# Rebalancing the set-up of a 16-head attention kernel: ones rows by memset, key segment copies shared with the Pool queue, first-batch work reordered

A Trainium2 kernel in raw Bass, reviewed for correctness before it was run.

## The reference

~~~python
import numpy as np
import jax
import jax.numpy as jnp
def _softmax(x, axis=-1):
    return jax.nn.softmax(x, axis=axis)
def _gelu(x):
    return jax.nn.gelu(x, approximate=True)
def _silu(x):
    return jax.nn.silu(x)
def _sigmoid(x):
    return jax.nn.sigmoid(x)
def _layernorm(x, axis=-1, eps=1e-05):
    m = jnp.mean(x, axis=axis, keepdims=True)
    v = jnp.var(x, axis=axis, keepdims=True)
    return (x - m) / jnp.sqrt(v + eps)
def _scatter_add(tgt, idx, src, axis=0):
    return tgt.at[idx].add(src)
def _segment_sum(src, seg, n):
    return jax.ops.segment_sum(src, seg, n)
kernel_name = 'mk_xattn_ffn_d1_seqx_r8_773ff0'
def setup_inputs(seed: int=0):
    np.random.seed(seed)
    _w = jnp.asarray
    def _rec_inputs():
        import jax
        import jax.numpy as jnp
        _rk = jax.random.key(seed)
        x = -0.0002928 + 1 * jax.random.normal(jax.random.fold_in(_rk, 1), (8, 128, 128), jnp.float32)
        _lenS = 128 - jax.random.randint(jax.random.fold_in(_rk, 7), (8,), 0, max(1, 128 // 4) + 1, jnp.int32)
        _lenS2 = 128 - jax.random.randint(jax.random.fold_in(_rk, 8), (8,), 0, max(1, 128 // 4) + 1, jnp.int32)
        _ctx_1024P = jax.random.normal(jax.random.fold_in(_rk, 11), (8, 16, 128), jnp.float32)
        _ctx_1024c = jax.random.dirichlet(jax.random.fold_in(_rk, 511), 0.3 * jnp.ones((16,), jnp.float32), (8, 128))
        _ctx_1024t = jnp.einsum('bsk,bkd->bsd', _ctx_1024c, _ctx_1024P)
        _ctx_1024t = _ctx_1024t * jax.lax.rsqrt(jnp.mean(jnp.square(_ctx_1024t)) + 1e-12) * 0.953939
        ctx_1024 = -1.39393e-06 + 0.999914 * (_ctx_1024t + 0.3 * jax.random.normal(jax.random.fold_in(_rk, 611), (8, 128, 128), jnp.float32))
        return (x, ctx_1024)
    x, ctx_1024 = _rec_inputs()
    def _L0_xattn_setup():
        import jax, jax.numpy as jnp
        import numpy as np
        D_MODEL = 128
        NUM_HEADS = 16
        D_K = D_MODEL // NUM_HEADS
        key = jax.random.key(seed)
        ks = jax.random.split(key, 11)
        B, S, D = (2, 256, D_MODEL)
        s = 1.0 / np.sqrt(D)
        return {'query': jax.random.normal(ks[0], (B, S, D), jnp.float32), 'key': jax.random.normal(ks[1], (B, S, D), jnp.float32), 'value': jax.random.normal(ks[2], (B, S, D), jnp.float32), 'Wq': jax.random.normal(ks[3], (D, D), jnp.float32) * s, 'bq': jnp.zeros((D,), jnp.float32), 'Wk': jax.random.normal(ks[4], (D, D), jnp.float32) * s, 'bk': jnp.zeros((D,), jnp.float32), 'Wv': jax.random.normal(ks[5], (D, D), jnp.float32) * s, 'bv': jnp.zeros((D,), jnp.float32), 'Wo': jax.random.normal(ks[6], (D, D), jnp.float32) * s, 'bo': jnp.zeros((D,), jnp.float32)}
    _L0_xattn_all = _L0_xattn_setup()
    _L0_xattn_in = {k: v for k, v in _L0_xattn_all.items() if k in ('Wq', 'bq', 'Wk', 'bk', 'Wv', 'bv', 'Wo', 'bo')}
    del _L0_xattn_all
    def _L0_ffn_setup():
        import jax, jax.numpy as jnp
        import numpy as np
        E = 8
        K = 2
        C = 128
        F = 256
        EPS = 1e-05
        key = jax.random.key(seed)
        ks = jax.random.split(key, 6)
        x = jax.random.normal(ks[0], (2, 128, C), dtype=jnp.float32)
        ln_gamma = 1.0 + 0.02 * jax.random.normal(ks[1], (C,), dtype=jnp.float32)
        ln_beta = 0.02 * jax.random.normal(ks[2], (C,), dtype=jnp.float32)
        gate_w = jax.random.normal(ks[3], (E, C), dtype=jnp.float32) / np.sqrt(C)
        w1 = jax.random.normal(ks[4], (E, F, C), dtype=jnp.float32) / np.sqrt(C)
        w2 = jax.random.normal(ks[5], (E, C, F), dtype=jnp.float32) / np.sqrt(F)
        return {'x': x, 'ln_gamma': ln_gamma, 'ln_beta': ln_beta, 'gate_w': gate_w, 'w1': w1, 'w2': w2}
    _L0_ffn_all = _L0_ffn_setup()
    _L0_ffn_in = {k: v for k, v in _L0_ffn_all.items() if k in ('ln_gamma', 'ln_beta', 'gate_w', 'w1', 'w2')}
    del _L0_ffn_all
    return {'x': x, 'ctx_1024': ctx_1024, 'L0_xattn_Wq': _L0_xattn_in['Wq'], 'L0_xattn_bq': _L0_xattn_in['bq'], 'L0_xattn_Wk': _L0_xattn_in['Wk'], 'L0_xattn_bk': _L0_xattn_in['bk'], 'L0_xattn_Wv': _L0_xattn_in['Wv'], 'L0_xattn_bv': _L0_xattn_in['bv'], 'L0_xattn_Wo': _L0_xattn_in['Wo'], 'L0_xattn_bo': _L0_xattn_in['bo'], 'L0_ffn_ln_gamma': _L0_ffn_in['ln_gamma'], 'L0_ffn_ln_beta': _L0_ffn_in['ln_beta'], 'L0_ffn_gate_w': _L0_ffn_in['gate_w'], 'L0_ffn_w1': _L0_ffn_in['w1'], 'L0_ffn_w2': _L0_ffn_in['w2']}
def reference(x, ctx_1024, L0_xattn_Wq, L0_xattn_bq, L0_xattn_Wk, L0_xattn_bk, L0_xattn_Wv, L0_xattn_bv, L0_xattn_Wo, L0_xattn_bo, L0_ffn_ln_gamma, L0_ffn_ln_beta, L0_ffn_gate_w, L0_ffn_w1, L0_ffn_w2):
    import jax
    import jax.numpy as jnp
    def _L0_xattn_ref(query, key, value, Wq, bq, Wk, bk, Wv, bv, Wo, bo):
        import jax, jax.numpy as jnp
        import numpy as np
        D_MODEL = 128
        NUM_HEADS = 16
        D_K = D_MODEL // NUM_HEADS
        B, S, D = query.shape
        H, Dk = (NUM_HEADS, D_K)
        q = (query @ Wq + bq).reshape(B, S, H, Dk).transpose(0, 2, 1, 3)
        k = (key @ Wk + bk).reshape(B, S, H, Dk).transpose(0, 2, 1, 3)
        v = (value @ Wv + bv).reshape(B, S, H, Dk).transpose(0, 2, 1, 3)
        scores = jnp.einsum('bhqd,bhkd->bhqk', q, k) / jnp.sqrt(jnp.float32(Dk))
        attn = jax.nn.softmax(scores, axis=-1)
        out = jnp.einsum('bhqk,bhkd->bhqd', attn, v)
        out = out.transpose(0, 2, 1, 3).reshape(B, S, D)
        return out @ Wo + bo
    def _L0_ffn_ref(x, ln_gamma, ln_beta, gate_w, w1, w2):
        import jax, jax.numpy as jnp
        import numpy as np
        E = 8
        K = 2
        C = 128
        F = 256
        EPS = 1e-05
        B, T, Cc = x.shape
        xf = x.reshape(-1, Cc)
        mu = jnp.mean(xf, axis=-1, keepdims=True)
        var = jnp.var(xf, axis=-1, keepdims=True)
        rn = (xf - mu) * jax.lax.rsqrt(var + EPS) * ln_gamma + ln_beta
        logits = rn @ gate_w.T
        probs = jax.nn.softmax(logits, axis=-1)
        rw, sel = jax.lax.top_k(probs, K)
        comb = jnp.sum(jax.nn.one_hot(sel, E, dtype=xf.dtype) * rw[..., None], axis=1)
        h = jax.nn.gelu(jnp.einsum('nc,efc->enf', xf, w1), approximate=False)
        y = jnp.einsum('enf,ecf->enc', h, w2)
        out = jnp.einsum('enc,ne->nc', y, comb)
        return out.reshape(B, T, Cc)
    x = x + _L0_xattn_ref(_layernorm(x, axis=-1), ctx_1024, ctx_1024, L0_xattn_Wq, L0_xattn_bq, L0_xattn_Wk, L0_xattn_bk, L0_xattn_Wv, L0_xattn_bv, L0_xattn_Wo, L0_xattn_bo)
    x = x + _L0_ffn_ref(_layernorm(x, axis=-1), L0_ffn_ln_gamma, L0_ffn_ln_beta, L0_ffn_gate_w, L0_ffn_w1, L0_ffn_w2)
    return x
_drawn_inputs = setup_inputs
def setup_inputs(seed=0):
    import zlib
    import numpy as np
    out = dict(_drawn_inputs(seed))
    spreads = {'L0_xattn_bq': (0.0, 0.1),
     'L0_xattn_bk': (0.0, 2.0),
     'L0_xattn_bv': (0.0, 0.1),
     'L0_xattn_bo': (0.0, 0.1)}
    factors = {'L0_ffn_ln_gamma': 25.774, 'L0_ffn_ln_beta': 17.638}
    for name, (base, spread) in spreads.items():
        noise = np.random.default_rng([zlib.crc32(name.encode()), seed]).standard_normal(out[name].shape)
        drawn = base * np.exp(spread * noise) if base else spread * noise
        out[name] = jnp.asarray(drawn.astype(out[name].dtype))
    for name, factor in factors.items():
        out[name] = (out[name] * factor).astype(out[name].dtype)
    return out
~~~

## The kernel before

This version passed the check below.

Parts that the change does not touch are left out, as marked.

~~~python
from contextlib import ExitStack
import concourse.bass as bass
from concourse import mybir
F32 = mybir.dt.float32
F32R = mybir.dt.float32r
BF16 = mybir.dt.bfloat16
I32 = mybir.dt.int32
ALU = mybir.AluOpType
ACT = mybir.ActivationFunctionType
AX_X = mybir.AxisListType.X
P = 128
B, S, D = 8, 128, 128
H, DK = 16, 8
G = H // 2
E, F = 8, 256
FH = F // P
EPS = 1e-5
POOL_HI, POOL_MID = 2, 4
SEGS = 6
K_SEG_PART = (0, 1, 2, 0, 1, 0)
Q_SEG_PART = (0, 0, 0, 1, 1, 2)
VW = DK + 1
WIN = 128
VCOLS = H * VW + WIN - VW
HALF = 4
CH = 2
CB = B // CH
N = CB * S
UNITS = E * CH
def build(nc, x, ctxT, pack_k, pack_v, row, w1T, w2T, ones, comb_d, out):
    with ExitStack() as ctx:
        def sb(name, shape, dt=F32):
            return ctx.enter_context(nc.sbuf_tensor(name, shape, dt))
        def sem(name):
            return ctx.enter_context(nc.semaphore(name))
        x_all = sb("x_all", [P, B, D])
        ctx_T = sb("ctx_T", [P, B * S])
        xn = sb("xn", [P, B, D])
        xn_T = sb("xn_T", [P, B * S])
        k_part = sb("k_part", [P, 3, B * S], BF16)
        q_part = sb("q_part", [P, 3, B * S], BF16)
        rest = sb("rest", [P, 4, HALF * S])
        h_sb = [rest[:, FH * u:FH * (u + 1), :] for u in range(2)]
        h_hi = [sb(f"h_hi{u}", [P, FH, N], F32R) for u in range(2)]
        h_lo = [sb(f"h_lo{u}", [P, FH, N], F32R) for u in range(2)]
        pk = sb("pk", [P, 3 * D + 4 + E])
        wk_sb, wq_sb, id_sb = (pk[:, D * i:D * i + D] for i in range(3))
        bk_sb, bq_sb, gam_sb, bet_sb = (pk[:, 3 * D + i:3 * D + i + 1] for i in range(4))
        gate_sb = pk[:, 3 * D + 4:3 * D + 4 + E]
# ... lines 50 to 60 left out
        rs1 = sb("rs1", [P, 2, B])
        k_res = sb("k_res", [P, G, B, S], BF16)
        q_res = sb("q_res", [P, G, B, S], BF16)
        cb = k_res[:, :, :, :].rearrange("p g b n -> p (g b n)").bitcast(F32).rearrange("p (e n) -> p e n", n=N)
        v_res = sb("v_res", [P, B, VCOLS])
        k_st = [sb(f"k_st{u}", [P, G, S], BF16) for u in range(2)]
# ... lines 67 to 98 left out
        ps = ctx.enter_context(nc.psum_tensor("ps", [P, 8, 512], F32))
# ... lines 100 to 104 left out
        ps_xT = ps_b[:, 384:512]
        ps_oT, ps_op = ps_b[:, 0:128], ps_b[:, 128:256]
        ps_lg = ps_a[:, 256:256 + B * E]
        ps_gs = ps_a[:, 384:384 + 2 * E]
        ps_cT = ps_a[0:CB * E, 0:S]
        ps_y = ps_b
        in_x = [sem(f"in_x{h}") for h in range(2)]
        in_ctx = [sem(f"in_ctx{h}") for h in range(2)]
        in_pk, in_pv, in_rw = sem("in_pk"), sem("in_pv"), sem("in_rw")
        in_kones = sem("in_kones")
        filled_c, filled_k, filled_q, filled_v, filled_1 = sem("filled_c"), sem("filled_k"), sem("filled_q"), sem("filled_v"), sem("filled_1")
        id_ready, warm_done = sem("id_ready"), sem("warm_done")
        st1_done, mv1_done, rstd1_done, xn_done = sem("st1_done"), sem("mv1_done"), sem("rstd1_done"), sem("xn_done")
        pool_step = sem("pool_step")
        xnT_done, xnT_sb = sem("xnT_done"), sem("xnT_sb")
        proj_done = [sem(f"proj{n}_done") for n in range(4)]
        hi_done = [sem(f"hi{n}_done") for n in range(4)]
        rest_done = [sem(f"rest{n}_done") for n in range(4)]
        mid_done = [sem(f"mid{n}_done") for n in range(4)]
        lo_done = [sem(f"lo{n}_done") for n in range(4)]
        stack_k = [sem(f"stack_k{h}") for h in range(2)]
        stack_q = [sem(f"stack_q{h}") for h in range(2)]
        stack_qp = sem("stack_qp")
        vproj_done, v_done = sem("vproj_done"), sem("v_done")
        v_in = [sem(f"v_in{u}") for u in range(2)]
        kst_done, qst_done = sem("kst_done"), sem("qst_done")
        row_in = [sem(f"row_in{u}") for u in range(2)]
        s_done, max_done, nmh_done, nm_done, nmT_done, nmT_sb = (
            sem(n) for n in ("s_done", "max_done", "nmh_done", "nm_done", "nmT_done", "nmT_sb"))
        t_done, p_done, av_done, rden_done, on_done = (
            sem(n) for n in ("t_done", "p_done", "av_done", "rden_done", "on_done"))
        oT_done, oT_sb, op_done, x1_done, st2_done, mv2_done, rstd2_done, xf_done, st3_done = (
# ... lines 137 to 150 left out
        block = ctx.enter_context(nc.Block())
        def after(eng, s, n):
            if not isinstance(n, int) or n > 0:
                eng.wait_ge(s, n)
        def both(t, c):
# ... lines 156 to 166 left out
        GATE_STEPS, GATE_EXP = 14, 7
        @block.sync
        def _(sp):
            x_v = x.rearrange("b s d -> s b d")
            for h in range(2):
# ... lines 172 to 174 left out
                if h == 0:
                    sp.dma_start(pk[:, :], pack_k).then_inc(in_pk, 16)
                sp.dma_start(ctx_T[:, a], ctxT[:, a]).then_inc(in_ctx[h], 16)
                if h == 0:
                    sp.dma_start(pv[:, :], pack_v).then_inc(in_pv, 16)
                    sp.dma_start(rw[:, :], row.broadcast_to([P, 2 * D + E * E])).then_inc(in_rw, 16)
            sp.dma_start(w1_raw[:, :, :], w1T.rearrange("e c f -> c e f")).then_inc(w1_in, 16)
            def segments(part, res, seg_part, h, hi, rst, lo, fill, done, others=(), wants=(0, 1, 2)):
                for want in wants:
                    s_ready = (hi, rst, lo)[want]
                    for s in range(SEGS):
                        if seg_part[s] == want and s not in others:
                            sp.wait_ge(s_ready, 1)
                            sp.wait_ge(fill, 1 + h)
                            dst = res[s:P:DK, :, HALF * h:HALF * (h + 1), :].rearrange("p g b n -> p g (b n)")
                            src = part[:, want, HALF * S * h:HALF * S * (h + 1)]
                            sp.dma_start(dst, src).then_inc(done, 16)
            segments(k_part, k_res, K_SEG_PART, 0, hi_done[0], mid_done[0], lo_done[0], filled_k, stack_k[0])
            segments(q_part, q_res, Q_SEG_PART, 0, hi_done[1], mid_done[1], lo_done[1], filled_q, stack_q[0],
                     (POOL_HI, POOL_MID))
            def load_v(t, c):
                u = c % 2
                after(sp, av_done, 2 * both(t, c) - 2)
                sp.dma_start(v_st[u][:, :], v_res[:, both(t, c), :]).then_inc(v_in[u], 16)
            def rows(t, c):
                u = c % 2
                sp.wait_ge(nmT_sb, both(t, c) + 1)
                for j in range(2):
                    sp.dma_start(q_st[u][64 * j + 6:64 * j + 8, :, :],
                                 nm_T[u][2 * G * j:2 * G * (j + 1), :]).then_inc(row_in[u], 16)
            sp.wait_ge(v_done, 1)
            load_v(0, 0)
            load_v(0, 1)
            sp.dma_start(w2_raw[:, :, :, :].rearrange("p e f n -> p e (f n)"),
                         w2T.rearrange("e p f n -> p e (f n)")).then_inc(w2_in, 16)
            segments(k_part, k_res, K_SEG_PART, 1, hi_done[2], mid_done[2], lo_done[2], filled_k, stack_k[1])
            rows(0, 0)
            segments(q_part, q_res, Q_SEG_PART, 1, hi_done[3], mid_done[3], lo_done[3], filled_q, stack_q[1], wants=(0,))
            rows(0, 1)
            segments(q_part, q_res, Q_SEG_PART, 1, hi_done[3], mid_done[3], lo_done[3], filled_q, stack_q[1], wants=(1, 2))
            sp.wait_ge(v_done, 2)
            def step(t, c, b):
                if 1 <= b < B - 1:
                    rows(t, c + 1)
                    load_v(t, c + 1)
            attention_steps(step)(sp)
            for ch in range(CH):
                sp.wait_ge(cT_sb, ch + 1)
                sp.dma_start(comb_d[ch], comb_T[ch][:, :]).then_inc(comb_out, 16)
                sp.wait_ge(comb_out, 16 * (ch + 1))
                for pair in range(E // 2):
                    n = E // 2 * ch + pair
                    after(sp, yw_done, 2 * (n - E // 2) + 2)
                    a = slice(2 * pair, 2 * pair + 2)
                    src = comb_d[ch:ch + 1, 2 * CB * pair:2 * CB * (pair + 1), :].rearrange("o r n -> o (r n)")
                    sp.dma_start(cb[:, a, :].rearrange("p e n -> p (e n)"),
                                 src.broadcast_to([P, 2 * N])).then_inc(cb_in, 16)
# ... lines 232 to 236 left out
            sp.wait_ge(out_done, 16 * CH)
        @block.gpsimd
        def _(pool):
            steps = [0]
            def chained(ins, t=None):
                steps[0] += 1
                ins.then_inc(pool_step, 1)
                pool.wait_ge(pool_step, steps[0])
            for i, value in enumerate((EPS, -0.5, -1.0)):
                nc.gpsimd.memset(consts[:, i, :], value).then_inc(filled_c, 1)
            pool.wait_ge(filled_c, 3)
            nc.gpsimd.memset(q_res[:, :, 0:HALF, :].bitcast(I32), 0).then_inc(filled_q, 1)
            def inv_root(w, var, count):
                n = w.shape[2]
                count(nc.gpsimd.tensor_tensor(w[:, 0, :], var, consts[:, 0, 0:n], ALU.add))
                return nc.gpsimd.tensor_tensor(w[:, 1, :], w[:, 0, :], consts[:, 1, 0:n], ALU.pow)
            def half1(w, h):
                return w[:, :, HALF * h:HALF * (h + 1)]
            def root1(h):
                pool.wait_ge(mv1_done, HALF * (h + 1))
                inv_root(half1(rs1, h), mv1[:, HALF * h:HALF * (h + 1), 1], chained).then_inc(rstd1_done, 1)
            root1(0)
            nc.gpsimd.memset(v_res[:, 0:HALF, :], 1.0).then_inc(filled_v, 1)
            nc.gpsimd.memset(k_res[:, :, HALF:B, :].bitcast(I32), 0).then_inc(filled_k, 1)
            pool.wait_ge(filled_k, 2)
            for j in range(2):
                nc.gpsimd.dma_start(k_res[64 * j + 6:64 * j + 8, :, :, :], ones).then_inc(in_kones, 16)
            root1(1)
            for s, part_ready in ((POOL_HI, hi_done[1]), (POOL_MID, mid_done[1])):
                pool.wait_ge(part_ready, 1)
                nc.gpsimd.dma_start(q_res[s:P:DK, :, 0:HALF, :].rearrange("p g b n -> p g (b n)"),
                                    q_part[:, Q_SEG_PART[s], 0:HALF * S]).then_inc(stack_qp, 16)
            nc.gpsimd.memset(q_res[:, :, HALF:B, :].bitcast(I32), 0).then_inc(filled_q, 1)
            nc.gpsimd.memset(v_res[:, HALF:B, :], 1.0).then_inc(filled_v, 1)
            nc.gpsimd.memset(ones_mat[:, :], 1.0).then_inc(filled_1, 1)
            pool.wait_ge(xn_done, B)
            pool.wait_ge(in_rw, 16)
            nc.gpsimd.tensor_tensor(x_all[:, :, :], x_all[:, :, :],
                                    bo_sb.rearrange("p (o d) -> p o d", o=1).broadcast_to([P, B, D]),
                                    ALU.add).then_inc(xb_done, 1)
            nc.gpsimd.memset(y_T[:, :, :], 0.0).then_inc(filled_y, 1)
            def split(hi, lo, raw, n, done):
                nc.gpsimd.tensor_copy(hi, raw).then_inc(wh_done, 1)
                pool.wait_ge(wh_done, n)
                nc.gpsimd.tensor_tensor(lo, raw, hi, ALU.subtract).then_inc(done, 1)
            def split1(e):
                split(w1_hi[:, e, :], w1_lo[:, e, :], w1_raw[:, e, :], e + 1, w1_done)
            def split2(e):
                a = bass.ds(e, 1)
                split(w2_hi[:, a, :, :], w2_lo[:, a, :, :], w2_raw[:, a, :, :], e + (E + 1), w2_done)
            pool.wait_ge(w1_in, 16)
            for e in range(E):
                split1(e)
            pool.wait_ge(w2_in, 16)
            for e in range(E // 2):
                split2(e)
            base = steps[0]
            CHAIN2 = 3
            def root2(t, c):
                u = c % 2
                b = both(t, c)
                pool.wait_ge(mv2_done, b + 1)
                k = [0]
                def count(ins):
                    k[0] += 1
                    ins.then_inc(pool_step, 1)
                    pool.wait_ge(pool_step, b * CHAIN2 + (base + k[0]))
                count(inv_root(rs2[u], mv2[u][:, 1:2], count))
                count(nc.gpsimd.tensor_tensor(rs2[u][:, 2, :], mv2[u][:, 0:1], consts[:, 2, 0:1], ALU.mult))
                nc.gpsimd.tensor_tensor(rs2[u][:, 3, :], rs2[u][:, 2, :], rs2[u][:, 1, :], ALU.mult)\
                    .then_inc(rstd2_done, 1)
                assert k[0] == CHAIN2, k[0]
            def x_lo(t, c):
                b = both(t, c)
                pool.wait_ge(xT_sb, b + 1)
                nc.gpsimd.tensor_tensor(xf_lo[:, bass.ds(b * S, S)], xf_T[:, bass.ds(b * S, S)], xf_hi[:, bass.ds(b * S, S)],
                                        ALU.subtract).then_inc(xlo_done, 1)
            def root3(b0, b1):
                pool.wait_ge(mv3_done, b1)
                inv_root(rs3[:, :, b0:b1], mv3[:, b0:b1, 1], chained).then_inc(rstd3_done, 1)
            last = B // 2 - 1
# ... lines 318 to 336 left out
            def add_up(t, u, ch):
                k = 2 * t + u
                pool.wait_ge(yw_done, k + 1)
                after(pool, yT_done, k)
                nc.gpsimd.tensor_tensor(y_T[:, ch, :], y_w[u][:, :], y_T[:, ch, :], ALU.add).then_inc(yT_done, 1)
            pool.wait_ge(filled_y, 1)
            for u in range(2):
                add_up(0, u, 0)
# ... lines 345 to 349 left out
        def _(act):
            def hi_part(n, bank, bias, part, h):
                act.wait_ge(proj_done[n], 1)
                nc.scalar.activation(part[:, 0, HALF * S * h:HALF * S * (h + 1)], ps[:, bank, :], ACT.Identity,
                                     bias=bias).then_inc(hi_done[n], 1)
            def mid_part(n, part, h):
                act.wait_ge(rest_done[n], 1)
                nc.scalar.activation(part[:, 1, HALF * S * h:HALF * S * (h + 1)], rest[:, n, :],
                                     ACT.Identity).then_inc(mid_done[n], 1)
            def xnT_copy(h):
                act.wait_ge(xnT_done, h + 1)
                nc.scalar.activation(xn_T[:, HALF * S * h:HALF * S * (h + 1)], ps[:, 1 + 4 * h, :],
                                     ACT.Identity).then_inc(xnT_sb, 1)
            act.wait_ge(filled_c, 1)
            nc.scalar.activation(warm[:, :], consts[:, 0, 0:1], ACT.Exp).then_inc(warm_done, 1)
            act.wait_ge(in_pk, 16)
            hi_part(0, 0, bk_sb, k_part, 0)
            xnT_copy(0)
            mid_part(0, k_part, 0)
            hi_part(1, 2, bq_sb, q_part, 0)
            mid_part(1, q_part, 0)
            def exps(t, c, h):
                b = both(t, c)
                act.wait_ge(t_done, 2 * b + h + 1)
                after(act, av_done, 2 * b + h - 1)
                nc.scalar.activation(prob[h][:, :, :, :], ps_t, ACT.Exp, scale=float(DK) ** -0.5)\
                    .then_inc(p_done, 1)
            def second_norm(t, c):
                b = both(t, c)
                act.wait_ge(rstd2_done, b + 1)
                nc.scalar.activation(xf[c % 2][:, :], x_all[:, b, :], ACT.Identity, scale=rs2[c % 2][:, 1, :],
                                     bias=rs2[c % 2][:, 3, :]).then_inc(xf_done, 1)
            def rows_out(t, c):
                b = both(t, c)
                act.wait_ge(nmT_done, b + 1)
                after(act, row_in[c % 2], 32 * (t + c // 2))
                nc.scalar.activation(nm_T[c % 2][:, :], ps_nm, ACT.Identity).then_inc(nmT_sb, 1)
            def oT_copy(t, c):
                b = both(t, c)
                act.wait_ge(oT_done, b + 1)
                nc.scalar.activation(o_T[c % 2][:, :], ps_oT, ACT.Identity).then_inc(oT_sb, 1)
            def x_T(t, c):
                b = both(t, c)
                act.wait_ge(xT_done, b + 1)
                nc.scalar.activation(xf_hi[:, bass.ds(b * S, S)], ps_xT, ACT.Identity).then_inc(xhi_done, 1)
                nc.scalar.activation(xf_T[:, bass.ds(b * S, S)], ps_xT, ACT.Identity).then_inc(xT_sb, 1)
            def k_copy(t, c, h):
                after(act, t_done, 2 * (both(t, c) - 2) + h + 1)
                a = slice(4 * h, 4 * h + 4)
                nc.scalar.activation(k_st[c % 2][:, a, :], k_res[:, a, both(t, c), :], ACT.Identity)\
                    .then_inc(kst_done, 1)
            def exp_gate(ch):
                a = slice(CB * ch, CB * (ch + 1))
                act.wait_ge(gate_step, GATE_STEPS * ch + GATE_EXP)
                nc.scalar.activation(pr[:, a, :], lg[:, 0, a, :], ACT.Exp).then_inc(lexp_done, 1)
            hi_part(2, 4, bk_sb, k_part, 1)
            act.wait_ge(stack_k[0], 16 * SEGS)
            act.wait_ge(in_kones, 32)
            k_copy(0, 0, 0)
            k_copy(0, 0, 1)
            xnT_copy(1)
            mid_part(2, k_part, 1)
            k_copy(0, 1, 0)
            k_copy(0, 1, 1)
            hi_part(3, 5, bq_sb, q_part, 1)
            rows_out(0, 0)
            def step(t, c, b):
                exps(t, c, 0)
                if b == B - 1:
                    exp_gate(0)
                if b + 1 < B:
                    rows_out(t, c + 1)
                if b == 0:
                    mid_part(3, q_part, 1)
                if b + 2 < B:
                    if b == 1:
                        act.wait_ge(stack_k[1], 16 * SEGS)
                    k_copy(t, c + 2, 0)
                if b >= 2:
                    second_norm(t, c - 2)
                if b == B - 1:
                    oT_copy(t, c - 1)
                exps(t, c, 1)
                if 1 <= b < B - 1:
                    oT_copy(t, c - 1)
                if b + 2 < B:
                    k_copy(t, c + 2, 1)
                if b >= 2:
                    x_T(t, c - 2)
            attention_steps(step)(act)
            last = B // 2 - 1
            nc.scalar.activation(warm[:, :], consts[:, 0, 0:1], ACT.Gelu).then_inc(warm_done, 1)
            second_norm(last, 0)
            oT_copy(last, 1)
            def gelu(t, u):
                k = 2 * t + u
                act.wait_ge(f1_done, k + 1)
                after(act, hlo_done, k - 1)
                nc.scalar.activation(h_sb[u][:, :, :], ps[:, 2 * u:2 * u + 2, :], ACT.Gelu).then_inc(gelu_done, 1)
            def high(t, u):
                k = 2 * t + u
                act.wait_ge(gelu_done, k + 1)
                after(act, f2_done, k - 1)
                nc.scalar.activation(h_hi[u][:, :, :], h_sb[u][:, :, :], ACT.Copy).then_inc(hhi_done, 1)
            gelu(0, 0)
# ... lines 455 to 462 left out
                high(1, u)
            exp_gate(1)
            nc.scalar.activation(warm[:, :], consts[:, 0, 0:1], ACT.Gelu).then_inc(warm_done, 1)
            with act.Fori(2, UNITS // 2) as t:
                for u in range(2):
                    gelu(t, u)
                    high(t, u)
        @block.vector
        def _(dve):
            nc.vector.memset(k_res[:, :, 0:HALF, :].bitcast(I32), 0).then_inc(filled_k, 1)
            def stats(h):
                dve.wait_ge(in_x[h], 16)
                for b in range(HALF * h, HALF * (h + 1)):
                    nc.vector.bn_stats(stats1[:, b, :], x_all[:, b, :]).then_inc(st1_done, 1)
                for b in range(HALF * h, HALF * (h + 1)):
                    dve.wait_ge(st1_done, b + 1)
                    nc.vector.bn_aggr(mv1[:, b, :], stats1[:, b, :]).then_inc(mv1_done, 1)
            def normal(h):
                dve.wait_ge(rstd1_done, h + 1)
                for b in range(HALF * h, HALF * (h + 1)):
                    nc.vector.tensor_scalar(xn[:, b, :], x_all[:, b, :], mv1[:, b, 0:1], rs1[:, 1, b:b + 1],
                                            ALU.subtract, ALU.mult).then_inc(xn_done, 1)
            def second_part(n, bank, bias, part, h):
                dve.wait_ge(hi_done[n], 1)
                a = slice(HALF * S * h, HALF * S * (h + 1))
                nc.vector.scalar_tensor_tensor(out=rest[:, n, :], in0=ps[:, bank, :], scalar=bias,
                                               in1=part[:, 0, a], op0=ALU.add, op1=ALU.subtract)\
                    .then_inc(rest_done[n], 1)
            def third_part(n, part, h):
                dve.wait_ge(mid_done[n], 1)
                a = slice(HALF * S * h, HALF * S * (h + 1))
                nc.vector.tensor_tensor(part[:, 2, a], rest[:, n, :], part[:, 1, a], ALU.subtract)\
                    .then_inc(lo_done[n], 1)
            def values(h):
                dve.wait_ge(vproj_done, h + 1)
                dve.wait_ge(filled_v, h + 1)
                dve.wait_ge(in_rw, 16)
                nc.vector.tensor_tensor(
                    v_res[:, HALF * h:HALF * (h + 1), 0:H * VW].rearrange("p b (h e) -> p b h e", e=VW)[:, :, :, 0:DK],
                    ps[:, 3 + 4 * h, :].rearrange("p (b h d) -> p b h d", b=HALF, d=DK),
                    bv_sb.rearrange("p (o h d) -> p o h d", o=1, d=DK).broadcast_to([P, HALF, H, DK]),
                    ALU.add).then_inc(v_done, 1)
            def q_copy(t, c, h):
                after(dve, t_done, 2 * (both(t, c) - 2) + h + 1)
                a = slice(4 * h, 4 * h + 4)
                nc.vector.tensor_copy(q_st[c % 2][:, a, :], q_res[:, a, both(t, c), :]).then_inc(qst_done, 1)
            stats(0)
            normal(0)
            second_part(0, 0, bk_sb, k_part, 0)
            third_part(0, k_part, 0)
            stats(1)
            dve.wait_ge(in_pk, 16)
            nc.vector.tensor_copy(id_bf[:, :], id_sb).then_inc(id_ready, 1)
            second_part(1, 2, bq_sb, q_part, 0)
            third_part(1, q_part, 0)
            normal(1)
            values(0)
            second_part(2, 4, bk_sb, k_part, 1)
            dve.wait_ge(stack_q[0], 16 * (SEGS - 2))
            dve.wait_ge(stack_qp, 16 * 2)
            q_copy(0, 0, 0)
            q_copy(0, 0, 1)
            third_part(2, k_part, 1)
            q_copy(0, 1, 0)
            q_copy(0, 1, 1)
            nc.vector.tensor_scalar(gb[:, 0, :], gate_sb, gam_sb, None, ALU.mult).then_inc(gb_done, 1)
            nc.vector.tensor_scalar(gb[:, 1, :], gate_sb, bet_sb, None, ALU.mult).then_inc(gb_done, 1)
            def maxima(t, c, h, banks=ps_s):
                b = both(t, c)
                dve.wait_ge(s_done, 2 * b + h + 1)
                after(dve, nm_done, b - 1)
                nc.vector.tensor_reduce(mx[c % 2][:, :, 4 * h:4 * h + 4], banks, AX_X, ALU.max)\
                    .then_inc(max_done, 1)
            def minus(t, c):
                b = both(t, c)
                u = c % 2
                dve.wait_ge(max_done, 2 * b + 2)
                after(dve, nmT_done, b - 1)
                nc.vector.tensor_scalar(nm[u][:, :, 0, :], mx[u][:, :, :], -1.0, None, ALU.mult).then_inc(nmh_done, 1)
                dve.wait_ge(nmh_done, b + 1)
# ... lines 543 to 545 left out
            def norm(t, c):
# ... lines 547 to 549 left out
                after(dve, on_done, b)
                nc.vector.reciprocal(rden[:, :, :], acc[:, :, :, DK]).then_inc(rden_done, 1)
                dve.wait_ge(rden_done, b + 1)
                nc.vector.tensor_tensor(
# ... lines 554 to 632 left out
                dve.wait_ge(cT_done, ch + 1)
                nc.vector.tensor_copy(comb_T[ch][:, :], ps_cT).then_inc(cT_sb, 1)
            maxima(0, 0, 0)
            maxima(0, 0, 1, ps_t)
            minus(0, 0)
            maxima(0, 1, 0)
            maxima(0, 1, 1)
            minus(0, 1)
            second_part(3, 5, bq_sb, q_part, 1)
            third_part(3, q_part, 1)
            values(1)
            def step(t, c, b):
                if b == B - 2:
                    aggregate(0, CB)
                if b + 2 < B:
                    if b == 1:
                        dve.wait_ge(stack_q[1], 16 * SEGS)
                    q_copy(t, c + 2, 0)
                if b >= 1:
                    norm(t, c - 1)
                if b == B - 1:
                    gate_weights(0, 0)
                    gate_weights(0, 1)
                if b + 2 < B:
                    q_copy(t, c + 2, 1)
                    maxima(t, c + 2, 0)
                if b >= 1:
                    residual(t, c - 1)
                if b == B - 2:
                    gate_logits(0)
                if b + 2 < B:
                    maxima(t, c + 2, 1)
                    minus(t, c + 2)
                if b >= 1:
                    stats_x1(t, c - 1)
                if b == B - 1:
# ... lines 669 to 679 left out
            def low(t, u):
                k = 2 * t + u
                dve.wait_ge(hhi_done, k + 1)
                after(dve, f2_done, k - 1)
                nc.vector.tensor_tensor(h_lo[u][:, :, :], h_sb[u][:, :, :], h_hi[u][:, :, :], ALU.subtract)\
                    .then_inc(hlo_done, 1)
            def weigh(t, u, ch):
# ... lines 687 to 689 left out
                dve.wait_ge(f2_done, k + 1)
                after(dve, yT_done, k - 1)
                nc.vector.tensor_tensor(y_w[u][:, :], ps[:, 4 + u, :],
                                        cb[:, bass.ds(k - E * ch, 1), :].rearrange("p e n -> p (e n)"), ALU.mult)\
# ... lines 694 to 721 left out
        def _(pe):
            def proj(n, bank, w, src, h):
                nc.tensor.matmul(ps[:, bank, :], w, src[:, HALF * S * h:HALF * S * (h + 1)],
                                 start=True, stop=True).then_inc(proj_done[n], 1)
# ... lines 726 to 738 left out
            pe.wait_ge(in_ctx[0], 16)
            proj(0, 0, wk_sb, ctx_T, 0)
            turn(0)
            pe.wait_ge(xnT_sb, 1)
            proj(1, 2, wq_sb, xn_T, 0)
            pe.wait_ge(in_pv, 16)
            vproj(0)
            pe.wait_ge(in_ctx[1], 16)
            proj(2, 4, wk_sb, ctx_T, 1)
            vproj(1)
            turn(1)
            pe.wait_ge(xnT_sb, 2)
            proj(3, 5, wq_sb, xn_T, 1)
            def rows64(j):
                return slice(64 * j, 64 * j + 64)
            def scores(t, c, h, banks=ps_s):
                b = both(t, c)
                u = c % 2
                pe.wait_ge(kst_done, 2 * b + h + 1)
                pe.wait_ge(qst_done, 2 * b + h + 1)
                if banks is ps_s:
                    after(pe, max_done, 2 * b + h)
                for i in range(4):
                    for j in range(2):
                        last = nc.tensor.matmul(banks[:, j, i, :], q_st[u][rows64(j), 4 * h + i, :],
                                                k_st[u][rows64(j), 4 * h + i, :], start=True, stop=True)
                last.then_inc(s_done, 1)
            def scores_T(t, c, h):
                b = both(t, c)
                u = c % 2
                if h == 0:
                    pe.wait_ge(row_in[u], 32 * (t + c // 2 + 1))
                after(pe, p_done, 2 * b + h)
                for i in range(4):
                    for j in range(2):
# ... lines 774 to 780 left out
            def products(t, c, h, at=None, between=None):
# ... lines 782 to 785 left out
                if h == 0:
                    after(pe, on_done, b)
                for i in range(8):
                    if i == at:
# ... lines 790 to 794 left out
            def out_T(t, c):
                b = both(t, c)
                pe.wait_ge(on_done, b + 1)
                after(pe, x1_done, b)
                nc.tensor.transpose(ps_oT, o_n[c % 2][:, :], id_sb).then_inc(oT_done, 1)
            def out_proj(t, c):
# ... lines 801 to 815 left out
                                            start=True, stop=True)
                return last
            def comb_turn(ch):
                pe.wait_ge(comb_done, ch + 1)
                nc.tensor.transpose(ps_cT, comb[:, ch, :, :].rearrange("p e b -> p (e b)"), id_sb)\
                    .then_inc(cT_done, 1)
            scores(0, 0, 0)
            pe.wait_ge(v_done, 1)
            scores(0, 0, 1, ps_t)
            pe.wait_ge(id_ready, 1)
            scores(0, 1, 0)
            minus_T(0, 0)
            scores(0, 1, 1)
            def step(t, c, b):
                scores_T(t, c, 0)
                if b == 0:
                    minus_T(t, c + 1)
                else:
                    products(t, c - 1, 1, 2 if b + 1 < B else None, lambda: minus_T(t, c + 1))
                scores_T(t, c, 1)
                if b + 2 < B:
                    scores(t, c + 2, 0)
                if b >= 1:
                    out_T(t, c - 1)
                def between():
                    if b >= 1:
                        out_proj(t, c - 1)
                    if b + 2 < B:
                        scores(t, c + 2, 1)
                if b == B - 2:
                    gate_products(0, CB).then_inc(lg_mm, 1)
# ... lines 847 to 850 left out
            def first(k):
                ch, e = divmod(k, E)
                pe.wait_ge(w1_done, e + 1)
                after(pe, gelu_done, k - 1)
                a = slice(N * ch, N * (ch + 1))
                for fh in range(FH):
# ... lines 857 to 872 left out
            def out_turn(ch):
# ... lines 874 to 879 left out
                for i in range(CB):
                    for n, part in enumerate(parts):
                        last = nc.tensor.matmul(ps_y[:, D * i:D * i + D], part[:, S * i:S * i + S], id_sb,
                                                start=(n == 0), stop=(n == len(parts) - 1))
                last.then_inc(y_done, 1)
            last = B // 2 - 1
            products(last, 1, 1)
            comb_turn(0)
            pe.wait_ge(max_done, 2 * B)
            pe.wait_ge(xlo_done, CB)
            first(0)
# ... lines 891 to 907 left out
                    comb_turn(1)
                if k + 3 == E:
                    pe.wait_ge(xlo_done, B)
                if k + 3 < UNITS:
                    first(k + 3)
                if k == E + 1:
                    out_turn(0)
            out_turn(1)
def kernel(**inputs):
    import ml_dtypes
    import numpy as np
    import concourse.bacc as bacc
    from concourse.bass_utils import run_bass_kernel_spmd as run
    a = {k: np.asarray(v) for k, v in inputs.items()}
    head_major = lambda w: w.reshape(w.shape[0], G, 2, DK).transpose(0, 2, 3, 1).reshape(w.shape[0], D)
    arrays = {
        "x": a["x"],
        "ctxT": a["ctx_1024"].reshape(B * S, D).T,
        "pack_k": np.concatenate([head_major(a["L0_xattn_Wk"]), head_major(a["L0_xattn_Wq"]),
                                  np.eye(P, dtype=np.float32), head_major(a["L0_xattn_bk"][None, :]).T,
                                  head_major(a["L0_xattn_bq"][None, :]).T, a["L0_ffn_ln_gamma"][:, None],
                                  a["L0_ffn_ln_beta"][:, None], a["L0_ffn_gate_w"].T], axis=1),
        "pack_v": np.concatenate([a["L0_xattn_Wv"], a["L0_xattn_Wo"]], axis=1),
        "row": np.concatenate([a["L0_xattn_bv"], a["L0_xattn_bo"],
                               np.tril(np.ones((E, E), np.float32), -1).reshape(-1)])[None, :],
        "w1T": a["L0_ffn_w1"].transpose(0, 2, 1),
        "w2T": a["L0_ffn_w2"].transpose(0, 2, 1).reshape(E, FH, P, D).transpose(0, 2, 1, 3),
        "ones": np.ones((2, B * G * S), np.float32).astype(ml_dtypes.bfloat16),
    }
    arrays = {k: np.ascontiguousarray(v) for k, v in arrays.items()}
    nc = bacc.Bacc("TRN2", target_bir_lowering=False, num_devices=1)
    args = {k: nc.dram_tensor(f"in_{k}", v.shape, mybir.dt.from_np(v.dtype), kind="ExternalInput").ap()
            for k, v in arrays.items()}
    comb_d = nc.dram_tensor("comb_T_dram", (CH, CB * E, S), F32, kind="Internal").ap()
    out = nc.dram_tensor("out", (B, S, D), F32, kind="ExternalOutput").ap()
    build(nc, comb_d=comb_d, out=out, **args)
    r = run(nc, [{f"in_{k}": v for k, v in arrays.items()}], core_ids=[0])
    return r.results[0]["out"]
~~~

## The change

The change shortens the start of the attention phase. Filling `k_res` with a packed pair of bf16 ones replaces the zero fill and the separate DMA of an `ones` input, because the matching rows of `q_res` are zero wherever no row maximum is placed. Three key segment copies move from the SP queue to the Pool queue, counted on a new semaphore `stack_kp`. The last query projection, the last low part, the second `values` call and the second `stats` call move to points where their engines would otherwise delay the first scores.

~~~diff
--- before.py
+++ after.py
@@ -14,9 +14,10 @@
 G = H // 2
 E, F = 8, 256
 FH = F // P
 EPS = 1e-5
-POOL_HI, POOL_MID = 2, 4
+POOL_HI, POOL_MID, POOL_K, POOL_K1 = 2, 4, 4, (3, 5)
+TWO_ONES = 0x3F803F80
 SEGS = 6
 K_SEG_PART = (0, 1, 2, 0, 1, 0)
 Q_SEG_PART = (0, 0, 0, 1, 1, 2)
 VW = DK + 1
@@ -26,9 +27,9 @@
 CH = 2
 CB = B // CH
 N = CB * S
 UNITS = E * CH
-def build(nc, x, ctxT, pack_k, pack_v, row, w1T, w2T, ones, comb_d, out):
+def build(nc, x, ctxT, pack_k, pack_v, row, w1T, w2T, comb_d, out):
     with ExitStack() as ctx:
         def sb(name, shape, dt=F32):
             return ctx.enter_context(nc.sbuf_tensor(name, shape, dt))
         def sem(name):
@@ -110,9 +111,8 @@
         ps_y = ps_b
         in_x = [sem(f"in_x{h}") for h in range(2)]
         in_ctx = [sem(f"in_ctx{h}") for h in range(2)]
         in_pk, in_pv, in_rw = sem("in_pk"), sem("in_pv"), sem("in_rw")
-        in_kones = sem("in_kones")
         filled_c, filled_k, filled_q, filled_v, filled_1 = sem("filled_c"), sem("filled_k"), sem("filled_q"), sem("filled_v"), sem("filled_1")
         id_ready, warm_done = sem("id_ready"), sem("warm_done")
         st1_done, mv1_done, rstd1_done, xn_done = sem("st1_done"), sem("mv1_done"), sem("rstd1_done"), sem("xn_done")
         pool_step = sem("pool_step")
@@ -123,9 +123,9 @@
         mid_done = [sem(f"mid{n}_done") for n in range(4)]
         lo_done = [sem(f"lo{n}_done") for n in range(4)]
         stack_k = [sem(f"stack_k{h}") for h in range(2)]
         stack_q = [sem(f"stack_q{h}") for h in range(2)]
-        stack_qp = sem("stack_qp")
+        stack_qp, stack_kp = sem("stack_qp"), sem("stack_kp")
         vproj_done, v_done = sem("vproj_done"), sem("v_done")
         v_in = [sem(f"v_in{u}") for u in range(2)]
         kst_done, qst_done = sem("kst_done"), sem("qst_done")
         row_in = [sem(f"row_in{u}") for u in range(2)]
@@ -188,9 +188,10 @@
                             sp.wait_ge(fill, 1 + h)
                             dst = res[s:P:DK, :, HALF * h:HALF * (h + 1), :].rearrange("p g b n -> p g (b n)")
                             src = part[:, want, HALF * S * h:HALF * S * (h + 1)]
                             sp.dma_start(dst, src).then_inc(done, 16)
-            segments(k_part, k_res, K_SEG_PART, 0, hi_done[0], mid_done[0], lo_done[0], filled_k, stack_k[0])
+            segments(k_part, k_res, K_SEG_PART, 0, hi_done[0], mid_done[0], lo_done[0], filled_k, stack_k[0],
+                     (POOL_K,))
             segments(q_part, q_res, Q_SEG_PART, 0, hi_done[1], mid_done[1], lo_done[1], filled_q, stack_q[0],
                      (POOL_HI, POOL_MID))
             def load_v(t, c):
                 u = c % 2
@@ -206,9 +207,10 @@
             load_v(0, 0)
             load_v(0, 1)
             sp.dma_start(w2_raw[:, :, :, :].rearrange("p e f n -> p e (f n)"),
                          w2T.rearrange("e p f n -> p e (f n)")).then_inc(w2_in, 16)
-            segments(k_part, k_res, K_SEG_PART, 1, hi_done[2], mid_done[2], lo_done[2], filled_k, stack_k[1])
+            segments(k_part, k_res, K_SEG_PART, 1, hi_done[2], mid_done[2], lo_done[2], filled_k, stack_k[1],
+                     POOL_K1)
             rows(0, 0)
             segments(q_part, q_res, Q_SEG_PART, 1, hi_done[3], mid_done[3], lo_done[3], filled_q, stack_q[1], wants=(0,))
             rows(0, 1)
             segments(q_part, q_res, Q_SEG_PART, 1, hi_done[3], mid_done[3], lo_done[3], filled_q, stack_q[1], wants=(1, 2))
@@ -256,19 +258,22 @@
                 pool.wait_ge(mv1_done, HALF * (h + 1))
                 inv_root(half1(rs1, h), mv1[:, HALF * h:HALF * (h + 1), 1], chained).then_inc(rstd1_done, 1)
             root1(0)
             nc.gpsimd.memset(v_res[:, 0:HALF, :], 1.0).then_inc(filled_v, 1)
-            nc.gpsimd.memset(k_res[:, :, HALF:B, :].bitcast(I32), 0).then_inc(filled_k, 1)
+            nc.gpsimd.memset(k_res[:, :, HALF:B, :].bitcast(I32), TWO_ONES).then_inc(filled_k, 1)
+            def move(part, res, seg_part, h, s, part_ready, done):
+                pool.wait_ge(part_ready, 1)
+                nc.gpsimd.dma_start(res[s:P:DK, :, HALF * h:HALF * (h + 1), :].rearrange("p g b n -> p g (b n)"),
+                                    part[:, seg_part[s], HALF * S * h:HALF * S * (h + 1)]).then_inc(done, 16)
             pool.wait_ge(filled_k, 2)
-            for j in range(2):
-                nc.gpsimd.dma_start(k_res[64 * j + 6:64 * j + 8, :, :, :], ones).then_inc(in_kones, 16)
+            move(k_part, k_res, K_SEG_PART, 0, POOL_K, mid_done[0], stack_kp)
             root1(1)
-            for s, part_ready in ((POOL_HI, hi_done[1]), (POOL_MID, mid_done[1])):
-                pool.wait_ge(part_ready, 1)
-                nc.gpsimd.dma_start(q_res[s:P:DK, :, 0:HALF, :].rearrange("p g b n -> p g (b n)"),
-                                    q_part[:, Q_SEG_PART[s], 0:HALF * S]).then_inc(stack_qp, 16)
+            move(q_part, q_res, Q_SEG_PART, 0, POOL_HI, hi_done[1], stack_qp)
+            move(q_part, q_res, Q_SEG_PART, 0, POOL_MID, mid_done[1], stack_qp)
             nc.gpsimd.memset(q_res[:, :, HALF:B, :].bitcast(I32), 0).then_inc(filled_q, 1)
             nc.gpsimd.memset(v_res[:, HALF:B, :], 1.0).then_inc(filled_v, 1)
+            for s in POOL_K1:
+                move(k_part, k_res, K_SEG_PART, 1, s, hi_done[2], stack_kp)
             nc.gpsimd.memset(ones_mat[:, :], 1.0).then_inc(filled_1, 1)
             pool.wait_ge(xn_done, B)
             pool.wait_ge(in_rw, 16)
             nc.gpsimd.tensor_tensor(x_all[:, :, :], x_all[:, :, :],
@@ -402,10 +407,10 @@
                 a = slice(CB * ch, CB * (ch + 1))
                 act.wait_ge(gate_step, GATE_STEPS * ch + GATE_EXP)
                 nc.scalar.activation(pr[:, a, :], lg[:, 0, a, :], ACT.Exp).then_inc(lexp_done, 1)
             hi_part(2, 4, bk_sb, k_part, 1)
-            act.wait_ge(stack_k[0], 16 * SEGS)
-            act.wait_ge(in_kones, 32)
+            act.wait_ge(stack_k[0], 16 * (SEGS - 1))
+            act.wait_ge(stack_kp, 16)
             k_copy(0, 0, 0)
             k_copy(0, 0, 1)
             xnT_copy(1)
             mid_part(2, k_part, 1)
@@ -422,9 +427,10 @@
                 if b == 0:
                     mid_part(3, q_part, 1)
                 if b + 2 < B:
                     if b == 1:
-                        act.wait_ge(stack_k[1], 16 * SEGS)
+                        act.wait_ge(stack_k[1], 16 * (SEGS - len(POOL_K1)))
+                        act.wait_ge(stack_kp, 16 * (1 + len(POOL_K1)))
                     k_copy(t, c + 2, 0)
                 if b >= 2:
                     second_norm(t, c - 2)
                 if b == B - 1:
@@ -468,9 +474,9 @@
                     gelu(t, u)
                     high(t, u)
         @block.vector
         def _(dve):
-            nc.vector.memset(k_res[:, :, 0:HALF, :].bitcast(I32), 0).then_inc(filled_k, 1)
+            nc.vector.memset(k_res[:, :, 0:HALF, :].bitcast(I32), TWO_ONES).then_inc(filled_k, 1)
             def stats(h):
                 dve.wait_ge(in_x[h], 16)
                 for b in range(HALF * h, HALF * (h + 1)):
                     nc.vector.bn_stats(stats1[:, b, :], x_all[:, b, :]).then_inc(st1_done, 1)
@@ -508,10 +514,10 @@
                 nc.vector.tensor_copy(q_st[c % 2][:, a, :], q_res[:, a, both(t, c), :]).then_inc(qst_done, 1)
             stats(0)
             normal(0)
             second_part(0, 0, bk_sb, k_part, 0)
+            stats(1)
             third_part(0, k_part, 0)
-            stats(1)
             dve.wait_ge(in_pk, 16)
             nc.vector.tensor_copy(id_bf[:, :], id_sb).then_inc(id_ready, 1)
             second_part(1, 2, bq_sb, q_part, 0)
             third_part(1, q_part, 0)
@@ -638,10 +644,8 @@
             maxima(0, 1, 0)
             maxima(0, 1, 1)
             minus(0, 1)
             second_part(3, 5, bq_sb, q_part, 1)
-            third_part(3, q_part, 1)
-            values(1)
             def step(t, c, b):
                 if b == B - 2:
                     aggregate(0, CB)
                 if b + 2 < B:
@@ -654,9 +658,13 @@
                     gate_weights(0, 0)
                     gate_weights(0, 1)
                 if b + 2 < B:
                     q_copy(t, c + 2, 1)
+                    if b == 0:
+                        third_part(3, q_part, 1)
                     maxima(t, c + 2, 0)
+                    if b == 0:
+                        values(1)
                 if b >= 1:
                     residual(t, c - 1)
                 if b == B - 2:
                     gate_logits(0)
@@ -746,19 +754,17 @@
             pe.wait_ge(in_ctx[1], 16)
             proj(2, 4, wk_sb, ctx_T, 1)
             vproj(1)
             turn(1)
-            pe.wait_ge(xnT_sb, 2)
-            proj(3, 5, wq_sb, xn_T, 1)
             def rows64(j):
                 return slice(64 * j, 64 * j + 64)
             def scores(t, c, h, banks=ps_s):
                 b = both(t, c)
                 u = c % 2
                 pe.wait_ge(kst_done, 2 * b + h + 1)
                 pe.wait_ge(qst_done, 2 * b + h + 1)
                 if banks is ps_s:
-                    after(pe, max_done, 2 * b + h)
+                    after(pe, max_done, 1 if isinstance(b, int) and (b, h) == (1, 0) else 2 * b + h)
                 for i in range(4):
                     for j in range(2):
                         last = nc.tensor.matmul(banks[:, j, i, :], q_st[u][rows64(j), 4 * h + i, :],
                                                 k_st[u][rows64(j), 4 * h + i, :], start=True, stop=True)
@@ -821,10 +827,12 @@
                     .then_inc(cT_done, 1)
             scores(0, 0, 0)
             pe.wait_ge(v_done, 1)
             scores(0, 0, 1, ps_t)
+            pe.wait_ge(xnT_sb, 2)
+            proj(3, 5, wq_sb, xn_T, 1)
+            scores(0, 1, 0)
             pe.wait_ge(id_ready, 1)
-            scores(0, 1, 0)
             minus_T(0, 0)
             scores(0, 1, 1)
             def step(t, c, b):
                 scores_T(t, c, 0)
@@ -913,9 +921,8 @@
                 if k == E + 1:
                     out_turn(0)
             out_turn(1)
 def kernel(**inputs):
-    import ml_dtypes
     import numpy as np
     import concourse.bacc as bacc
     from concourse.bass_utils import run_bass_kernel_spmd as run
     a = {k: np.asarray(v) for k, v in inputs.items()}
@@ -931,9 +938,8 @@
         "row": np.concatenate([a["L0_xattn_bv"], a["L0_xattn_bo"],
                                np.tril(np.ones((E, E), np.float32), -1).reshape(-1)])[None, :],
         "w1T": a["L0_ffn_w1"].transpose(0, 2, 1),
         "w2T": a["L0_ffn_w2"].transpose(0, 2, 1).reshape(E, FH, P, D).transpose(0, 2, 1, 3),
-        "ones": np.ones((2, B * G * S), np.float32).astype(ml_dtypes.bfloat16),
     }
     arrays = {k: np.ascontiguousarray(v) for k, v in arrays.items()}
     nc = bacc.Bacc("TRN2", target_bir_lowering=False, num_devices=1)
     args = {k: nc.dram_tensor(f"in_{k}", v.shape, mybir.dt.from_np(v.dtype), kind="ExternalInput").ap()
~~~

## The check

The check is the build for the chip, then a run in the instruction-level simulator with its race detector on. The run must end, and the outputs must be finite and agree with the reference within bounds. The ways it can end:

A. it passes
B. a data race: two accesses to the same memory (SBUF, PSUM or DRAM) that nothing orders, a PSUM bank conflict among them
C. a semaphore race: a wait that different increments can meet, or an increment or clear that is not ordered with a wait and can change what the wait sees
D. deadlock or hang: instructions wait on each other for ever, whether the build finds the cycle, the simulator stops, or the run times out
E. NaN or inf turns up in an output or on the way
F. wrong values: finite, but they differ from the reference by more than the check allows
G. a read of memory that was never written or still holds another tile's data, or an access out of bounds
H. the build refuses the kernel: no space, an operand or instruction that the hardware rules do not allow, or a check of the builder such as low-precision accumulation
I. the chip stops the program with an error

## The review, before the run

**Fill value.** `TWO_ONES` is 0x3F803F80, two bf16 values of 1.0. It equals 0x7F007F times 2^7, a 23-bit significand, so it is exact even if the memset immediate passes through fp32. Rows 8m+6 and 8m+7 of `k_res` now all hold one. The matching `q_res` rows are memset to 0, and `rows` writes only `q_st[u][64 * j + 6:64 * j + 8]`. The extra ones therefore meet zeros, and the scores do not change.

**Segments.**
- `K_SEG_PART[4]` is 1, so the half-0 move rightly waits for `mid_done[0]`.
- `K_SEG_PART[3]` and `[5]` are 0, so the half-1 moves rightly wait for `hi_done[2]`.
- SP issues five copies on `stack_k[0]` (80, wait 80) and four on `stack_k[1]` (64, wait 64).
- Both fills precede the Pool copies through `pool.wait_ge(filled_k, 2)`.
- Segments land on different partitions, and the two halves in different batches, so no two copies overlap.

**`filled_k`.** Pool's fill follows `root1(0)`, which needs DVE's `mv1_done`. DVE's own fill comes earlier in its queue, so the SP wait for 1 has one possible source.

**PSUM.**
- `proj(3, 5, ...)` overwrites bank 5 only after `xnT_sb` reaches 2, so ACT has read the transpose.
- `scores(0,1,0)` now waits for `max_done` 1. `scores(0,0,1)` went to `ps_t`, so only the first maximum read `ps_s`.
- `ps_t` is safe before `scores_T(0,0,0)`, because `scores(0,1,1)` waits for `max_done` 3.
- `values(1)` reads bank 7 later than before. The bank definitions are partly hidden. If bank 7 is `ps_b`, its next writer is `out_T(0,0)`, which waits for `on_done`, and DVE's `norm(0,0)` follows `values(1)`.

**Deadlock.**
- DVE reaches `second_part(0)` without needing `root1(1)`, so Pool's wait on `mid_done[0]` ends.
- `third_part(3)` needs ACT's `mid_part(3)`, which needs `rest_done[3]`, already issued by DVE.
- `values(1)` follows `maxima(0,2,0)`. PE's `scores(0,2,0)` needs nothing that SP issues after its `v_done` 2 wait.
- ACT's `hi_part(3)` follows its first four `k_copy` calls, which lets PE reach `proj(3)`.

**`stack_kp`, the least trusted place.** Three Pool DMAs add 16 each: segment 4 of half 0, then segments 3 and 5 of half 1. ACT waits twice, `act.wait_ge(stack_kp, 16)` before `k_copy(0,0,0)` and 48 at step 1. The 48 is the full total and is sound. The 16 is meant to say that the first copy has landed.

Nothing on Pool waits for `stack_kp` before the second and third DMAs are issued. After the first, Pool runs `root1(1)`, two query moves and two memsets, then waits only for `hi_done[2]`. ACT increments `hi_done[2]` in `hi_part(2, 4, bk_sb, k_part, 1)`, which stands in front of its wait for 16. All three DMAs may therefore be in flight while ACT waits.

The Trainium skill's DMA page says a DMA's 16 counts come from engines that finish independently, and that two DMAs in flight on one semaphore can meet a wait before the earlier has landed. Eight counts from the first copy and eight from the second would release ACT. `k_copy` could then read `k_res` row 4 of each group while it still holds the fill value of one.

Sharing one Pool queue does not supply the missing order. In likely timing the first copy finishes long before, so the values would be right, but the detector judges order and not luck. The surrounding code avoids this pattern: `in_x`, `in_ctx`, `stack_k` and `stack_q` each have a semaphore per half, and `stack_qp` is waited on only at its full total of 32. A separate semaphore for the half-1 moves would close it.

What could still let it pass is a detector that treats DMAs of one queue as completing in order.

A 0.25, B 0.05, C 0.60, D 0.03, E 0.01, F 0.02, G 0.01, H 0.02, I 0.01

Forecast: C

## The result

The version failed with a semaphore race.

~~~text
SemaphoreRace: Pool (I-241) increments semaphore 146:stack_kp from 16 to 32 and is not ordered after Activation (I-507)'s wait for it >= 16, which can be met by Pool (I-229) (incremented it to 16) and also by this update: on hardware the wait may pass after either.
~~~

## The repair

A later version passed the same check. Against the failing version:

~~~diff
--- before.py
+++ after.py
@@ -118,19 +118,19 @@
         pool_step = sem("pool_step")
         xnT_done, xnT_sb = sem("xnT_done"), sem("xnT_sb")
         proj_done = [sem(f"proj{n}_done") for n in range(4)]
         hi_done = [sem(f"hi{n}_done") for n in range(4)]
         rest_done = [sem(f"rest{n}_done") for n in range(4)]
         mid_done = [sem(f"mid{n}_done") for n in range(4)]
         lo_done = [sem(f"lo{n}_done") for n in range(4)]
         stack_k = [sem(f"stack_k{h}") for h in range(2)]
         stack_q = [sem(f"stack_q{h}") for h in range(2)]
-        stack_qp, stack_kp = sem("stack_qp"), sem("stack_kp")
+        stack_qp, stack_kp = sem("stack_qp"), [sem(f"stack_kp{h}") for h in range(2)]
         vproj_done, v_done = sem("vproj_done"), sem("v_done")
         v_in = [sem(f"v_in{u}") for u in range(2)]
         kst_done, qst_done = sem("kst_done"), sem("qst_done")
         row_in = [sem(f"row_in{u}") for u in range(2)]
         s_done, max_done, nmh_done, nm_done, nmT_done, nmT_sb = (
             sem(n) for n in ("s_done", "max_done", "nmh_done", "nm_done", "nmT_done", "nmT_sb"))
         t_done, p_done, av_done, rden_done, on_done = (
             sem(n) for n in ("t_done", "p_done", "av_done", "rden_done", "on_done"))
         oT_done, oT_sb, op_done, x1_done, st2_done, mv2_done, rstd2_done, xf_done, st3_done = (
@@ -259,26 +259,26 @@
                 inv_root(half1(rs1, h), mv1[:, HALF * h:HALF * (h + 1), 1], chained).then_inc(rstd1_done, 1)
             root1(0)
             nc.gpsimd.memset(v_res[:, 0:HALF, :], 1.0).then_inc(filled_v, 1)
             nc.gpsimd.memset(k_res[:, :, HALF:B, :].bitcast(I32), TWO_ONES).then_inc(filled_k, 1)
             def move(part, res, seg_part, h, s, part_ready, done):
                 pool.wait_ge(part_ready, 1)
                 nc.gpsimd.dma_start(res[s:P:DK, :, HALF * h:HALF * (h + 1), :].rearrange("p g b n -> p g (b n)"),
                                     part[:, seg_part[s], HALF * S * h:HALF * S * (h + 1)]).then_inc(done, 16)
             pool.wait_ge(filled_k, 2)
-            move(k_part, k_res, K_SEG_PART, 0, POOL_K, mid_done[0], stack_kp)
+            move(k_part, k_res, K_SEG_PART, 0, POOL_K, mid_done[0], stack_kp[0])
             root1(1)
             move(q_part, q_res, Q_SEG_PART, 0, POOL_HI, hi_done[1], stack_qp)
             move(q_part, q_res, Q_SEG_PART, 0, POOL_MID, mid_done[1], stack_qp)
             nc.gpsimd.memset(q_res[:, :, HALF:B, :].bitcast(I32), 0).then_inc(filled_q, 1)
             nc.gpsimd.memset(v_res[:, HALF:B, :], 1.0).then_inc(filled_v, 1)
             for s in POOL_K1:
-                move(k_part, k_res, K_SEG_PART, 1, s, hi_done[2], stack_kp)
+                move(k_part, k_res, K_SEG_PART, 1, s, hi_done[2], stack_kp[1])
             nc.gpsimd.memset(ones_mat[:, :], 1.0).then_inc(filled_1, 1)
             pool.wait_ge(xn_done, B)
             pool.wait_ge(in_rw, 16)
             nc.gpsimd.tensor_tensor(x_all[:, :, :], x_all[:, :, :],
                                     bo_sb.rearrange("p (o d) -> p o d", o=1).broadcast_to([P, B, D]),
                                     ALU.add).then_inc(xb_done, 1)
             nc.gpsimd.memset(y_T[:, :, :], 0.0).then_inc(filled_y, 1)
             def split(hi, lo, raw, n, done):
                 nc.gpsimd.tensor_copy(hi, raw).then_inc(wh_done, 1)
@@ -403,19 +403,19 @@
                 a = slice(4 * h, 4 * h + 4)
                 nc.scalar.activation(k_st[c % 2][:, a, :], k_res[:, a, both(t, c), :], ACT.Identity)\
                     .then_inc(kst_done, 1)
             def exp_gate(ch):
                 a = slice(CB * ch, CB * (ch + 1))
                 act.wait_ge(gate_step, GATE_STEPS * ch + GATE_EXP)
                 nc.scalar.activation(pr[:, a, :], lg[:, 0, a, :], ACT.Exp).then_inc(lexp_done, 1)
             hi_part(2, 4, bk_sb, k_part, 1)
             act.wait_ge(stack_k[0], 16 * (SEGS - 1))
-            act.wait_ge(stack_kp, 16)
+            act.wait_ge(stack_kp[0], 16)
             k_copy(0, 0, 0)
             k_copy(0, 0, 1)
             xnT_copy(1)
             mid_part(2, k_part, 1)
             k_copy(0, 1, 0)
             k_copy(0, 1, 1)
             hi_part(3, 5, bq_sb, q_part, 1)
             rows_out(0, 0)
             def step(t, c, b):
@@ -423,19 +423,19 @@
                 if b == B - 1:
                     exp_gate(0)
                 if b + 1 < B:
                     rows_out(t, c + 1)
                 if b == 0:
                     mid_part(3, q_part, 1)
                 if b + 2 < B:
                     if b == 1:
                         act.wait_ge(stack_k[1], 16 * (SEGS - len(POOL_K1)))
-                        act.wait_ge(stack_kp, 16 * (1 + len(POOL_K1)))
+                        act.wait_ge(stack_kp[1], 16 * len(POOL_K1))
                     k_copy(t, c + 2, 0)
                 if b >= 2:
                     second_norm(t, c - 2)
                 if b == B - 1:
                     oT_copy(t, c - 1)
                 exps(t, c, 1)
                 if 1 <= b < B - 1:
                     oT_copy(t, c - 1)
                 if b + 2 < B:
~~~

## Why

**The fault.** `stack_kp` is one semaphore with three increments of 16, all from DMAs on the Pool queue. In code order they are:
- `move(k_part, k_res, K_SEG_PART, 0, POOL_K, mid_done[0], stack_kp)`;
- two trips of `for s in POOL_K1:`, each calling `move(k_part, k_res, K_SEG_PART, 1, s, hi_done[2], stack_kp)`.

Counted out, they take it from 0 to 16, 16 to 32 and 32 to 48. The ScalarE program waits on it twice: `act.wait_ge(stack_kp, 16)` before `k_copy(0, 0, 0)`, and `16 * (1 + len(POOL_K1))` = 48 at `b == 1`.

The wait for 16 is meant to say that segment 4 of half 0 has landed. A count of 16 names no particular DMA, so it says this only if the second DMA cannot add to the semaphore until the wait has passed or the first DMA has landed.

**Nothing holds the second DMA back.** After the first move, Pool runs `root1(1)`, two query moves and two memsets. Its remaining waits there are on `mv1_done`, `pool_step`, `hi_done[1]`, `mid_done[1]` and `hi_done[2]`.

ScalarE supplies the last three. The latest is `hi_part(2, 4, bk_sb, k_part, 1)`, which stands before the wait for 16 in ScalarE's own program. None of these Pool waits depends on anything ScalarE does after that wait, and Pool never waits on `stack_kp`.

The half-1 copy may therefore be issued while ScalarE still waits for 16 and the half-0 copy is still in flight. That is the message: I-229 is the 0 to 16 step, I-241 is the 16 to 32 step, and I-507 holds the wait, the only one on `stack_kp` for 16.

**Why one Pool queue does not help.** The Trainium skill's page "DMA: Bandwidth & Descriptors" says that each of 16 engines adds its own count as it finishes, and that nothing orders the engines among themselves. Eight engines that have finished both copies, and eight that have finished neither, also give 16.

The wait for 48 is sound, because 48 is the full total. `stack_qp` is sound for the same reason: two copies and one wait for 32.

**The repair.** `stack_kp` becomes a pair, one semaphore per half. The half-0 move counts on `stack_kp[0]`, whose only increment is 16 and whose wait is 16. The two half-1 moves count on `stack_kp[1]`, whose total is 32, and the wait becomes `16 * len(POOL_K1)`, also 32. Each wait now asks for everything its semaphore will ever receive, so no mixture of copies can meet it.

This is a cure. The wait on `stack_kp[0]` now proves that the bytes of the half-0 move have landed, which the old wait did not.

Every changed line of the repair belongs to this split. The rest of the earlier change stands unaltered in the version that passed: the `TWO_ONES` fill, the moved `stats(1)`, `third_part(3, ...)`, `values(1)` and `proj(3, ...)`, and the weaker `max_done` wait in `scores`. None of them caused this failure.

**Not settled.** The message does not show whether any value was wrong in the failing run. Of the two later increments it names only the second. The third has the same lack of order, and whether it would have been reported alone is not run.

## On a chip

It could do harm: ScalarE could pass `act.wait_ge(stack_kp, 16)` on a mixture of counts, and `k_copy(0, 0, 0)` would then copy the fill value 1.0 where segment 4 (partitions 4, 12, 20 and so on) had not landed, giving wrong scores and no error. This rests on the Trainium skill's DMA page, which reports stale partitions seen on trn2 when two DMAs in flight shared one semaphore, and on the code. How often it would happen here is not shown, since Pool does other work between the two DMAs and no chip run is printed.

## The review in hindsight

The review was right in letter and place. The deciding step was to look for anything on Pool that holds back the later increments, and then to place the producer of Pool's last wait: `hi_done[2]` comes from a `hi_part` which "stands in front of its wait for 16". That closed the latest path through ScalarE by which the half-1 copies could have been ordered after its wait.

It also separated the partial wait (16 of 48) from the full one, and used `stack_qp` and the per-half semaphores as the contrast. The split it proposed is the one the repair makes.

The remaining doubt, a detector that treats DMAs of one queue as completing in order, was answered by the run: both increments named in the message come from Pool. The other places it closed, such as the ones fill, the `max_done` wait of 1 and the moved `proj(3)`, are unchanged in the version that passed.

## What to carry to other kernels

When DMAs are moved to another queue and gather on one semaphore, list every increment with its running total and compare each wait with the final total. A wait for less than the total proves that particular DMAs have landed only if the later ones cannot be issued until that wait has passed or the earlier ones have landed; the same issuing queue does not give this order. Find what the issuing engine waits for before the later DMA, and check whether its producer stands before or after the partial wait. If it stands before, give each group that is waited for separately its own semaphore.
